# A change to a kernel

A Trainium2 kernel in raw Bass for eight cores. Each change is traced through the code before it is run; then its result is given, and at the end why.

## The inputs

From the reference program:

~~~python
kernel_name = 'mk_adj_preln_d2_adj_r2_20bb8a'
~~~

The reference program's inputs, by name, type and shape, before any split over the cores:

~~~text
x: float32 [8, 1024, 128]
adj: float32 [1024, 1024]
L0_gnn_Ws: float32 [3, 128, 128]
L0_gnn_bias: float32 [128]
L1_gnn_weight_1: float32 [128, 128, 7]
~~~

## The kernel

This version passes the check below.

~~~python
from contextlib import ExitStack
import concourse.bass as bass
from concourse import mybir
F32 = mybir.dt.float32
F16 = mybir.dt.float16
BF16 = mybir.dt.bfloat16
I32 = mybir.dt.int32
U8 = mybir.dt.uint8
ALU = mybir.AluOpType
ACT = mybir.ActivationFunctionType
AX = mybir.AxisListType
CORES = 8
P = 128
EXPONENT = 0x7F800000
ONE_ULP = 1 << 23
BIAS = 127
LEAST_DEGREE = 2.0 ** -45
PART_LOG = 14
PART = 2.0 ** PART_LOG
H_SCALE = 2.0 ** 11
ROW_ROOT = 32.5
EPS = 1e-5
SCALE_BYTE = 102.4
ROOT_BYTE = 94.9
HEAD = 5
BATCHES = ((0,), (1,), (2,), (3,), (4,), (5,), (6,), (7, 8))
def build(nc, x, adj_t, w0, bias, w1, out):
    _, M, F = x.shape
    N = M * P
    HALF = N // 2
    Q = M // 2
    with ExitStack() as ctx:
        def sb(name, shape, dt=F32):
            return ctx.enter_context(nc.sbuf_tensor(name, shape, dt))
        def sem(name):
            return ctx.enter_context(nc.semaphore(name))
        A32 = sb("A32", [P, M, M, P])
        ATh = sb("ATh", [P, M, M, P], F16)
        ATl = sb("ATl", [P, M, M, P], F16)
        AZh = sb("AZh", [P, M, P], F16)
        AZl = sb("AZl", [P, M, P], F16)
        A32z = sb("A32z", [P, P])
        x_in = sb("x_in", [P, M, F])
        xb = sb("xb", [P, M, F])
        xn = sb("xn", [P, M, F])
        x2 = sb("x2", [P, M, F])
        R0 = sb("R0", [P, M, F])
        G = sb("G", [P, M, F])
        HW = sb("HW", [P, M, 2, F])
        HV = sb("HV", [P, M, 4, F])
        XV = sb("XV", [P, M, F])
        R = sb("R", [P, M, F])
        result = sb("result", [P, M, F])
        Zh = [sb(f"Zh{i}", [P, M, F], F16) for i in range(2)]
        Zl = [sb(f"Zl{i}", [P, M, F], F16) for i in range(2)]
        hT = sb("hT", [P, N])
        hTh = sb("hTh", [P, N], F16)
        hTl = sb("hTl", [P, N], F16)
        wcat = [sb("w0_in", [P, 3, F]), sb("w1_in", [P, 7, F])]
        NB = [3, 4]
        Wh = sb("Wh", [P, NB[1] * F], F16)
        Wl = sb("Wl", [P, NB[1] * F], F16)
        bias_b = sb("bias_b", [P, F])
        ident = sb("ident", [P, P])
        ident_bf = sb("ident_bf", [P, P], BF16)
        ones_bf = sb("ones_bf", [P, P], BF16)
        ones_16 = sb("ones_16", [P, 1], F16)
        ones_rows_bf = sb("ones_rows_bf", [5, P], BF16)
        idle_src = sb("idle_src", [P, 4 * P], BF16)
        seed = sb("seed", [P, 1])
        first_root = sb("first_root", [P, 1])
        bn6 = sb("bn6", [P, M, 6])
        moments = sb("moments", [P, M, 2])
        var, sd, r0, nt, nt2, rstd, shift = (sb(n, [P, M]) for n in "var sd r0 nt nt2 rstd shift".split())
        gmax = sb("gmax", [P, M + 1])
        gmax_bf = gmax[:, :].bitcast(BF16).rearrange("p (m h) -> p m h", h=2)
        scale, back = (sb(n, [P, M + 1]) for n in "scale back".split())
        root_in, root, positive, rinv0, rinv, d0, d1, dinv, drho, dr2 = (
            sb(n, [P, M]) for n in "root_in root positive rinv0 rinv d0 d1 dinv drho dr2".split())
        zw0, zrow1, alpha0, alpha1, ev2, ev3, ev4 = (
            sb(n, [P, M]) for n in "zw0 zrow1 alpha0 alpha1 ev2 ev3 ev4".split())
        squares = sb("squares", [P, 5])
        squares_bf = squares[:, :].bitcast(BF16).rearrange("p (m h) -> p m h", h=2)
        frinv = sb("frinv", [P, 1])
        bcols, bcolp = sb("bcols", [P, 5]), sb("bcolp", [P, 5])
        bmax, bdiag, bound = sb("bmax", [5, 1]), sb("bdiag", [5, 5], BF16), sb("bound", [P, 5])
        wscale1, wback1, k0, c1k, dk = (
            sb(n, [P, 1]) for n in "wscale1 wback1 k0 c1k dk".split())
        c0, c0inv, c1, c1inv, c2, c2inv, c3, c3inv, c4, c4inv, grow, growp, growi, q2, q2p, q2i = (
            sb(n, [P, 1]) for n in
            "c0 c0inv c1 c1inv c2 c2inv c3 c3inv c4 c4inv grow growp growi q2 q2p q2i".split())
        def bank(name):
            return ctx.enter_context(nc.psum_tensor(name, [P, 512], F32))
        psY = [bank("psY0"), bank("psY1")]
        psT = [bank("psT0"), bank("psT1")]
        psW = [bank(f"psW{i}") for i in range(4)]
        Y_BANKS = (psY[0], psY[1], psW[0], psW[1], psW[2], psW[3], psT[0], psT[1])
        HW_BANKS = Y_BANKS[Q:]
        HV_BANKS = Y_BANKS[0:3]
        deg_ps = psY[0][:, 0:M]
        total_ps = psY[1][:, 0:M + 1]
        f_ps = psY[1][:, M + 1:M + 2]
        b_ps = psT[1][:, 0:P]
        x_landed = [sem(f"x_landed{a}") for a in range(2)]
        adj_landed = [sem(f"adj_landed{k}") for k in range(M)]
        (w0_landed, w1_landed, bias_landed, out_landed, consts, ident_made, dve_step, w0_ready, w1_ready,
         gram, gram_max, total, scaled, zeroed, at_hi, at_lo, at_lo_head, at_lo_last, zd_hi, zd_lo, diag_hi, diag_lo,
         ln_var, ln_sd, ln_shift, xn_first, xn_act, xn_pool, xn_dve, xT_done, hT_hi, hT_lo,
         w_hi, w_lo, w1_scaled, g_done, hw_done, hw_copied, g_copied, degrees, root_in_ready, root_ready, f_col, f_sum, z_scale,
         b_squares, b_roots, b_cols, b_row_ps, b_row, b_bc_ps, b_bound_read,
         z_hi, z_lo, y_done, r_made, r0_done, xb_done, x2_done, hv_ps, hv_copied, xv_made,
         result_made) = (sem(n) for n in """w0_landed w1_landed bias_landed out_landed consts ident_made dve_step w0_ready
         w1_ready gram gram_max total scaled zeroed at_hi at_lo at_lo_head at_lo_last zd_hi zd_lo diag_hi diag_lo
         ln_var ln_sd ln_shift xn_first xn_act xn_pool xn_dve xT_done hT_hi hT_lo
         w_hi w_lo w1_scaled g_done hw_done hw_copied g_copied degrees root_in_ready root_ready f_col f_sum z_scale
         b_squares b_roots b_cols b_row_ps b_row b_bc_ps b_bound_read
         z_hi z_lo y_done r_made r0_done xb_done x2_done hv_ps hv_copied xv_made result_made""".split())
        def half(a):
            return slice(a * HALF, (a + 1) * HALF)
        def node_tile(t):
            return slice(t * P, (t + 1) * P)
        def tiles(a):
            return range(a * Q, (a + 1) * Q)
        def in_bank(t):
            return slice((t % Q) * F, (t % Q + 1) * F)
        def g_tile(t):
            return psW[t // Q][:, in_bank(t)]
        def y_tile(p, t):
            if p == 2:
                return Y_BANKS[Q + t // 2][:, t % 2 * F:(t % 2 + 1) * F]
            return Y_BANKS[t][:, 0:F]
        def slot(r):
            return r
        def batch_of(r):
            return [i for i, b in enumerate(BATCHES) if slot(r) in b][0]
        def y_count(p, t):
            return p * M + t + 1
        def z_ready(p, k):
            return p * M + k + 1
        def r_count(p, t):
            return {0: 0, 2: M, 3: 2 * M}[p] + t + 1
        def upper_half(ap):
            return ap.bitcast(BF16).rearrange("p (i h) -> p i h", h=2)[:, :, 1]
        block = ctx.enter_context(nc.Block())
        @block.sync
        def _(sp):
            def load_block(r):
                sp.dma_start(A32[:, r, :, :].rearrange("p k i -> p (k i)"), adj_t[r]).then_inc(adj_landed[r], 16)
            sp.dma_start(x_in[:, 0:Q, :], x[:, 0:Q, :]).then_inc(x_landed[0], 16)
            sp.dma_start(x_in[:, Q:M, :], x[:, Q:M, :]).then_inc(x_landed[1], 16)
            load_block(0)
            sp.dma_start(wcat[0][:, :, :], w0).then_inc(w0_landed, 16)
            for r in range(1, M):
                load_block(r)
            sp.dma_start(wcat[1][:, :, :], w1).then_inc(w1_landed, 16)
            sp.dma_start(bias_b[:, :], bias.partition_broadcast(P)).then_inc(bias_landed, 16)
            for t in range(M):
                sp.wait_ge(result_made, t + 1)
                sp.dma_start(out[t], result[:, t, :]).then_inc(out_landed, 16)
            sp.wait_ge(out_landed, 16 * M)
        @block.gpsimd
        def _(pool):
            nc.gpsimd.memset(ident[:, :], 0.0).then_inc(ident_made, 1)
            pool.wait_ge(ident_made, 1)
            nc.gpsimd.affine_select(out=ident[:, :], in_=ident[:, :], compare_op=ALU.not_equal, fill=1.0, base=0,
                                    pattern=[[-1, P]], channel_multiplier=1).then_inc(ident_made, 1)
            def zero_diagonal(out_ap, in_ap, done):
                nc.gpsimd.affine_select(out=out_ap, in_=in_ap, compare_op=ALU.not_equal, fill=0.0, base=0,
                                        pattern=[[-1, P]], channel_multiplier=1).then_inc(done, 1)
            def zero_hi(r):
                pool.wait_ge(at_hi, r + 1)
                zero_diagonal(AZh[:, r, :], ATh[:, r, r, :], zd_hi)
            def zero_lo(r):
                pool.wait_ge(at_lo_head, r + 1)
                zero_diagonal(AZl[:, r, :], ATl[:, r, r, :], zd_lo)
            pool.wait_ge(w0_landed, 16)
            nc.gpsimd.tensor_tensor(wcat[0][:, 1, :], wcat[0][:, 1, :], wcat[0][:, 0, :], ALU.subtract).then_inc(w0_ready, 1)
            pool.wait_ge(w0_ready, 1)
            nc.gpsimd.tensor_scalar(wcat[0][:, 0, :], wcat[0][:, 0, :], 2.0, 1.0, ALU.mult, ALU.mult).then_inc(w0_ready, 1)
            for r in range(M - 1):
                zero_hi(r)
                if r == M - 3:
                    pool.wait_ge(adj_landed[M - 1], 16)
                    zero_diagonal(A32z[:, :], A32[:, M - 1, M - 1, :], zeroed)
                zero_lo(r)
            pool.wait_ge(z_lo, M)
            pool.wait_ge(w1_landed, 16)
            for k in range(3):
                nc.gpsimd.tensor_tensor(wcat[1][:, k, :], wcat[1][:, k, :], wcat[1][:, k + 4, :], ALU.add).then_inc(w1_ready, 1)
            pool.wait_ge(bias_landed, 16)
            for a in range(2):
                pool.wait_ge(x_landed[a], 16)
            for t in range(M):
                nc.gpsimd.tensor_tensor(xb[:, t, :], x_in[:, t, :], bias_b[:, :], ALU.add).then_inc(xb_done, 1)
                pool.wait_ge(xb_done, t + 1)
                pool.wait_ge(hw_copied, t // 2 + 1)
                nc.gpsimd.tensor_tensor(R0[:, t, :], xb[:, t, :], HW[:, t, 0, :], ALU.add).then_inc(r0_done, 1)
            for a in range(2):
                pool.wait_ge(ln_shift, 2 + a)
                t = tiles(a)[3]
                nc.gpsimd.tensor_scalar(xn[:, t, :], x2[:, t, :], rstd[:, t:t + 1], shift[:, t:t + 1],
                                        ALU.mult, ALU.add).then_inc(xn_pool, 1)
            for t in range(M):
                pool.wait_ge(x2_done, t + 1)
                pool.wait_ge(hv_copied, t + 1)
                nc.gpsimd.tensor_tensor(XV[:, t, :], x2[:, t, :], HV[:, t, 3, :], ALU.add).then_inc(xv_made, 1)
        @block.scalar
        def _(act):
            def deviation(call, s):
                act.wait_ge(ln_var, call + 1)
                nc.scalar.activation(sd[:, s], var[:, s], ACT.Sqrt).then_inc(ln_sd, 1)
            def normalise(call, src, ts):
                act.wait_ge(ln_shift, call + 1)
                for t in ts:
                    nc.scalar.activation(xn[:, t, :], src[:, t, :], ACT.Identity, scale=rstd[:, t:t + 1],
                                         bias=shift[:, t:t + 1]).then_inc(xn_act, 1)
            def adjacency_hi(r):
                act.wait_ge(adj_landed[r], 16)
                act.wait_ge(scaled, batch_of(r) + 1)
                if r == M - 1:
                    nc.scalar.activation(ATh[:, r, 0:r, :], A32[:, r, 0:r, :], ACT.Copy, scale=scale[:, slot(r):slot(r) + 1])
                    act.wait_ge(zeroed, 1)
                    nc.scalar.activation(AZh[:, r, :], A32z[:, :], ACT.Copy,
                                         scale=scale[:, slot(r):slot(r) + 1]).then_inc(at_hi, 1)
                else:
                    nc.scalar.activation(ATh[:, r, :, :], A32[:, r, :, :], ACT.Copy,
                                         scale=scale[:, slot(r):slot(r) + 1]).then_inc(at_hi, 1)
            def last_diagonal_hi():
                r = M - 1
                nc.scalar.activation(ATh[:, r, r, :], A32[:, r, r, :], ACT.Copy,
                                     scale=scale[:, slot(r):slot(r) + 1]).then_inc(diag_hi, 1)
            def transposed(call, ps):
                act.wait_ge(xT_done, call + 1)
                nc.scalar.activation(hT[:, half(call)], ps[:, :], ACT.Relu, scale=1 / H_SCALE).then_inc(hT_hi, 1)
            def transposed_hi(call, ps):
                act.wait_ge(xT_done, call + 1)
                nc.scalar.activation(hTh[:, half(call % 2)], ps[:, :], ACT.Relu).then_inc(hT_hi, 1)
            def weights_hi():
                act.wait_ge(w1_scaled, 1)
                act.wait_ge(w1_ready, 3)
                nc.scalar.activation(Wh[:, :], wcat[1][:, 0:NB[1], :].rearrange("p k o -> p (k o)"), ACT.Copy,
                                     scale=wscale1[:, :]).then_inc(w_hi, 1)
            def split_hi(p, k, src, s):
                nc.scalar.activation(Zh[p % 2][:, k, :], src, ACT.Copy, scale=s).then_inc(z_hi, 1)
            def g_to_sbuf(a):
                act.wait_ge(g_done, (a + 1) * Q)
                nc.scalar.activation(G[:, a * Q:(a + 1) * Q, :].rearrange("p t f -> p (t f)"), psW[a][:, :],
                                     ACT.Copy).then_inc(g_copied, 1)
            def hw_to_sbuf(i):
                act.wait_ge(hw_done, i + 1)
                ps = HW_BANKS[i][:, :].rearrange("p (t w f) -> p t w f", t=2, w=2)
                nc.scalar.activation(HW[:, 2 * i:2 * i + 2, :, :], ps, ACT.Copy).then_inc(hw_copied, 1)
            def hv_to_sbuf(t):
                act.wait_ge(hv_ps, t + 1)
                nc.scalar.activation(HV[:, t, :, :].rearrange("p v f -> p (v f)"), HV_BANKS[t % 3][:, :], ACT.Copy,
                                     scale=wback1[:, :]).then_inc(hv_copied, 1)
            act.wait_ge(consts, 7)
            nc.scalar.activation(first_root[:, :], seed[:, :], ACT.Sqrt)
            act.wait_ge(ident_made, 2)
            nc.scalar.activation(ident_bf[:, :], ident[:, :], ACT.Copy).then_inc(ident_made, 1)
            deviation(0, slice(0, M))
            adjacency_hi(0)
            normalise(0, x_in, range(3, 6))
            adjacency_hi(1)
            transposed(0, psW[2])
            adjacency_hi(2)
            normalise(0, x_in, range(6, 7))
            adjacency_hi(3)
            normalise(0, x_in, range(7, M))
            adjacency_hi(4)
            transposed(1, psW[3])
            adjacency_hi(5)
            adjacency_hi(6)
            adjacency_hi(7)
            g_to_sbuf(0)
            g_to_sbuf(1)
            last_diagonal_hi()
            act.wait_ge(root_in_ready, 1)
            nc.scalar.activation(root[:, :], root_in[:, :], ACT.Sqrt).then_inc(root_ready, 1)
            act.wait_ge(z_scale, 1)
            for k in range(M):
                act.wait_ge(g_copied, k // Q + 1)
                split_hi(0, k, G[:, k, :], zw0[:, k:k + 1])
            for i in range(Q):
                hw_to_sbuf(i)
            act.wait_ge(b_squares, 1)
            nc.scalar.activation(bcols[:, :], squares[:, :], ACT.Sqrt).then_inc(b_roots, 1)
            act.wait_ge(z_scale, 2)
            for t in range(M):
                act.wait_ge(r_made, r_count(0, t))
                split_hi(1, t, R[:, t, :], zrow1[:, t:t + 1])
                if t == Q - 1:
                    weights_hi()
            deviation(1, slice(0, Q))
            normalise(1, x2, tiles(0)[:1])
            transposed_hi(2, psW[0])
            act.wait_ge(z_scale, 3)
            hv_to_sbuf(0)
            deviation(2, slice(Q, M))
            act.wait_ge(hv_copied, 1)
            split_hi(2, 0, HV[:, 0, 0, :], c2[:, :])
            hv_to_sbuf(1)
            normalise(2, x2, tiles(1)[:1])
            act.wait_ge(hv_copied, 2)
            split_hi(2, 1, HV[:, 1, 0, :], c2[:, :])
            for t in range(2, M):
                hv_to_sbuf(t)
                act.wait_ge(hv_copied, t + 1)
                split_hi(2, t, HV[:, t, 0, :], c2[:, :])
                if t == 2:
                    transposed_hi(3, psW[1])
            for p, s in ((3, c3), (4, c4)):
                for t in range(M):
                    act.wait_ge(r_made, r_count(p - 1, t))
                    split_hi(p, t, R[:, t, :], s[:, :])
        @block.tensor
        def _(pe):
            def norm_transposes(call, ps):
                for t in tiles(call % 2):
                    last = nc.tensor.transpose(ps[:, in_bank(t)], xn[:, t, :], ident[:, :])
                last.then_inc(xT_done, 1)
            def gram_of(blocks, ps):
                for i, b in enumerate(blocks):
                    last = nc.tensor.matmul(ps, upper_half(b), upper_half(b), start=(i == 0), stop=(i == len(blocks) - 1))
                return last
            def gram_bank(s):
                b = [i for i, batch in enumerate(BATCHES) if s in batch][0]
                i = BATCHES[b].index(s)
                return psT[b % 2][:, i * P:(i + 1) * P]
            def adjacency_gram(r):
                pe.wait_ge(adj_landed[r], 16)
                gram_of([A32[:, r, k, :] for k in range(M)], gram_bank(slot(r))).then_inc(gram, 1)
            def batch_total(b):
                pe.wait_ge(gram_max, b + 1)
                if b > 0:
                    pe.wait_ge(scaled, b)
                s = slice(BATCHES[b][0], BATCHES[b][-1] + 1)
                nc.tensor.matmul(total_ps[:, s], ones_bf[:, :], gmax_bf[:, s, 1], start=True, stop=True).then_inc(total, 1)
            def state_weights(out_ps, t, blocks):
                pe.wait_ge(hT_hi, t // Q + 1)
                return nc.tensor.matmul(out_ps, hT[:, node_tile(t)], wcat[0][:, blocks, :].rearrange("p k o -> p (k o)"),
                                        start=True, stop=True)
            def split_degrees(r):
                others = [k for k in range(M) if k != r]
                pe.wait_ge(at_hi, r + 1)
                for k in others:
                    nc.tensor.matmul(deg_ps[:, r:r + 1], ATh[:, r, k, :], ones_16[:, :], start=(k == others[0]), stop=False)
                if r < M - 1:
                    pe.wait_ge(zd_hi, r + 1)
                nc.tensor.matmul(deg_ps[:, r:r + 1], AZh[:, r, :], ones_16[:, :], start=False, stop=False)
                if r < M - 1:
                    pe.wait_ge(zd_lo, r + 1)
                else:
                    pe.wait_ge(at_lo_last, 1)
                nc.tensor.matmul(deg_ps[:, r:r + 1], AZl[:, r, :], ones_16[:, :], start=False, stop=False)
                pe.wait_ge(at_lo, r + 1)
                for k in others:
                    last = nc.tensor.matmul(deg_ps[:, r:r + 1], ATl[:, r, k, :], ones_16[:, :], start=False,
                                            stop=(k == others[-1]))
                last.then_inc(degrees, 1)
            def keep_clock_up(ps, n):
                for _ in range(n):
                    nc.tensor.matmul(ps[:, :], ident_bf[:, :], idle_src[:, :], start=True, stop=True)
            def first_products(t):
                state_weights(g_tile(t), t, slice(0, 1)).then_inc(g_done, 1)
            def second_product(t):
                return state_weights(HW_BANKS[t // 2][:, t % 2 * 2 * F:(t % 2 + 1) * 2 * F], t, slice(1, 3))
            def second_products(i):
                second_product(2 * i)
                second_product(2 * i + 1).then_inc(hw_done, 1)
            def adjacency(p, t, k):
                if p < 2 and k == t:
                    return AZh[:, t, :], AZl[:, t, :]
                return ATh[:, t, k, :], ATl[:, t, k, :]
            def bank_free(p, t):
                if p == 0:
                    if t in (2, 3):
                        pe.wait_ge(g_copied, 2)
                    elif t >= Q:
                        pe.wait_ge(hw_copied, t - Q + 1)
                    if t == M - 1:
                        pe.wait_ge(b_bound_read, 1)
                elif p == 1:
                    pe.wait_ge(r_made, r_count(0, t))
                elif p == 2:
                    if t % 2 == 0:
                        pe.wait_ge(x2_done, t // 2 + Q + 1)
                elif p == 3:
                    if t < Q:
                        pe.wait_ge(hv_copied, M)
                        pe.wait_ge(hT_lo, 2)
                    else:
                        pe.wait_ge(r_made, r_count(2, (t - Q) * 2 + 1))
                else:
                    pe.wait_ge(r_made, r_count(3, t))
            def product(p, t, ks):
                z, zl = Zh[p % 2], Zl[p % 2]
                if ks[0] == 0:
                    bank_free(p, t)
                if p == 0 and ks[0] == 0:
                    pe.wait_ge(at_hi, t + 1)
                    pe.wait_ge(at_lo, t + 1)
                    pe.wait_ge(zd_hi, min(t + 1, M - 1))
                    pe.wait_ge(zd_lo, min(t + 1, M - 1))
                for k in ks:
                    first = k == 0 and (p != 2 or t % 2 == 0)
                    h, l = adjacency(p, t, k)
                    pe.wait_ge(z_hi, z_ready(p, k))
                    nc.tensor.matmul(y_tile(p, t), h, z[:, k, :], start=first, stop=False)
                    nc.tensor.matmul(y_tile(p, t), l, z[:, k, :], start=False, stop=False)
                    pe.wait_ge(z_lo, z_ready(p, k))
                    last = nc.tensor.matmul(y_tile(p, t), h, zl[:, k, :], start=False,
                                            stop=(k == M - 1 and (p != 2 or t % 2 == 1)))
                    if k == M - 1:
                        last.then_inc(y_done, 1)
            def hv_high_products(t):
                if t >= 3:
                    pe.wait_ge(hv_copied, t - 2)
                pe.wait_ge(w_lo, 1)
                pe.wait_ge(hT_hi, t // Q + 3)
                h, ps = hTh[:, node_tile(t)], HV_BANKS[t % 3][:, :]
                nc.tensor.matmul(ps, h, Wh[:, :], start=True, stop=False)
                nc.tensor.matmul(ps, h, Wl[:, :], start=False, stop=False)
            def hv_low_products(t):
                pe.wait_ge(hT_lo, t // Q + 1)
                nc.tensor.matmul(HV_BANKS[t % 3][:, :], hTl[:, node_tile(t)], Wh[:, :], start=False,
                                 stop=True).then_inc(hv_ps, 1)
            def hv_products(t):
                hv_high_products(t)
                hv_low_products(t)
            def column_of_product(k):
                for t in range(M):
                    if k == 0:
                        bank_free(2, t)
                    h, l = adjacency(2, t, k)
                    pe.wait_ge(z_hi, z_ready(2, k))
                    nc.tensor.matmul(y_tile(2, t), h, Zh[0][:, k, :], start=(k == 0 and t % 2 == 0), stop=False)
                    nc.tensor.matmul(y_tile(2, t), l, Zh[0][:, k, :], start=False, stop=False)
                for t in range(M):
                    h, l = adjacency(2, t, k)
                    pe.wait_ge(z_lo, z_ready(2, k))
                    nc.tensor.matmul(y_tile(2, t), h, Zl[0][:, k, :], start=False, stop=False)
            pe.wait_ge(ident_made, 3)
            pe.wait_ge(consts, 7)
            keep_clock_up(psW[0], 16)
            adjacency_gram(0)
            keep_clock_up(psW[0], 2)
            batch_total(0)
            keep_clock_up(psW[0], 4)
            adjacency_gram(1)
            keep_clock_up(psW[0], 3)
            batch_total(1)
            pe.wait_ge(xn_first, 1)
            pe.wait_ge(xn_act, 1)
            norm_transposes(0, psW[2])
            keep_clock_up(psW[0], 1)
            adjacency_gram(2)
            keep_clock_up(psW[0], 2)
            batch_total(2)
            keep_clock_up(psW[0], 2)
            pe.wait_ge(w0_ready, 2)
            first_products(0)
            adjacency_gram(3)
            split_degrees(0)
            batch_total(3)
            first_products(1)
            adjacency_gram(4)
            split_degrees(1)
            batch_total(4)
            first_products(2)
            first_products(3)
            adjacency_gram(5)
            pe.wait_ge(xn_act, 5)
            norm_transposes(1, psW[3])
            batch_total(5)
            split_degrees(2)
            adjacency_gram(6)
            gram_of([wcat[0][:, i, :] for i in range(NB[0])], gram_bank(M)).then_inc(gram, 1)
            split_degrees(3)
            batch_total(6)
            second_product(0)
            adjacency_gram(7)
            split_degrees(4)
            first_products(4)
            batch_total(7)
            first_products(5)
            first_products(6)
            first_products(7)
            split_degrees(5)
            second_product(1).then_inc(hw_done, 1)
            second_product(2)
            split_degrees(6)
            second_product(3).then_inc(hw_done, 1)
            split_degrees(7)
            second_product(4)
            second_product(5).then_inc(hw_done, 1)
            pe.wait_ge(f_col, 1)
            nc.tensor.matmul(f_ps, ones_bf[:, :], squares_bf[:, 1:2, 1], start=True, stop=True).then_inc(f_sum, 1)
            second_product(6)
            for t in (0, 1):
                product(0, t, [0])
            second_product(7).then_inc(hw_done, 1)
            for k in range(1, M):
                for t in (0, 1):
                    product(0, t, [k])
            product(0, 2, range(M))
            pe.wait_ge(hw_copied, Q)
            pe.wait_ge(w1_ready, 3)
            gram_of([wcat[1][:, i, :] for i in range(NB[1])], b_ps).then_inc(gram, 1)
            product(0, 3, range(M))
            pe.wait_ge(b_cols, 1)
            nc.tensor.matmul(b_ps[0:5, :], upper_half(bcolp[:, :]), ident_bf[:, :], start=True,
                             stop=True).then_inc(b_row_ps, 1)
            product(0, 4, range(M))
            pe.wait_ge(b_row, 1)
            nc.tensor.matmul(b_ps[:, 0:5], ones_rows_bf[:, :], bdiag[:, :], start=True, stop=True).then_inc(b_bc_ps, 1)
            product(0, 5, range(M))
            product(0, 6, range(M))
            product(0, 7, range(M))
            def product_behind(p, head, last):
                for k in range(M):
                    for t in range(head):
                        product(p, t, [k])
                for t in range(head, last):
                    product(p, t, range(M))
            product_behind(1, 3, M - 1)
            pe.wait_ge(xn_act, M - 2)
            pe.wait_ge(xn_dve, 1)
            pe.wait_ge(xn_pool, 1)
            norm_transposes(2, psW[0])
            product(1, M - 1, range(M))
            pe.wait_ge(diag_lo, 1)
            hv_high_products(0)
            hv_high_products(1)
            hv_low_products(0)
            hv_low_products(1)
            hv_products(2)
            hv_products(3)
            column_of_product(0)
            pe.wait_ge(xn_act, M - 1)
            pe.wait_ge(xn_dve, 2)
            pe.wait_ge(xn_pool, 2)
            norm_transposes(3, psW[1])
            column_of_product(1)
            column_of_product(2)
            hv_products(4)
            hv_products(5)
            hv_products(6)
            column_of_product(3)
            hv_products(7)
            column_of_product(4)
            for t in range(M):
                product(2, t, range(Q + 1, M))
            product_behind(3, 4, M)
            product_behind(4, 4, M)
        @block.vector
        def _(dve):
            steps = [0]
            def step(instruction):
                instruction.then_inc(dve_step, 1)
                steps[0] += 1
                return steps[0]
            def tile_statistics(t, src, made=0):
                if made:
                    dve.wait_ge(x2_done, made)
                return step(nc.vector.bn_stats(bn6[:, t, :], src[:, t, :]))
            def norm_variance(ts, statistics):
                for t, n in zip(ts, statistics):
                    dve.wait_ge(dve_step, n)
                    last = nc.vector.bn_aggr(moments[:, t, :], bn6[:, t, :])
                dve.wait_ge(dve_step, step(last))
                s = slice(ts[0], ts[-1] + 1)
                nc.vector.tensor_scalar(var[:, s], moments[:, s, 1], EPS, None, ALU.add).then_inc(ln_var, 1)
            def norm_factors(call, s):
                dve.wait_ge(ln_sd, call + 1)
                n = step(nc.vector.reciprocal(r0[:, s], sd[:, s]))
                dve.wait_ge(dve_step, n)
                n = step(nc.vector.tensor_tensor(nt[:, s], r0[:, s], var[:, s], ALU.mult))
                dve.wait_ge(dve_step, n)
                n = step(nc.vector.scalar_tensor_tensor(nt2[:, s], nt[:, s], -0.5 * H_SCALE, r0[:, s], ALU.mult, ALU.mult))
                dve.wait_ge(dve_step, n)
                n = step(nc.vector.scalar_tensor_tensor(rstd[:, s], nt2[:, s], 1.5 * H_SCALE, r0[:, s], ALU.add, ALU.mult))
                dve.wait_ge(dve_step, n)
                nc.vector.scalar_tensor_tensor(shift[:, s], moments[:, s, 0], -1.0, rstd[:, s], ALU.mult,
                                               ALU.mult).then_inc(ln_shift, 1)
            def normalise(src, ts, done=xn_dve):
                for t in ts:
                    last = nc.vector.tensor_scalar(xn[:, t, :], src[:, t, :], moments[:, t, 0:1], rstd[:, t:t + 1],
                                                   ALU.subtract, ALU.mult)
                last.then_inc(done, 1)
            def transposed_lo(call, ps):
                h = half(call % 2)
                dve.wait_ge(hT_hi, call + 1)
                nc.vector.scalar_tensor_tensor(hTl[:, h], ps[:, :], 0.0, hTh[:, h], ALU.max, ALU.subtract).then_inc(hT_lo, 1)
            def power_of_two(out_ap, in_ap):
                return step(nc.vector.tensor_scalar(out_ap.bitcast(I32), in_ap.bitcast(I32), EXPONENT, None, ALU.bitwise_and))
            def inverse_power(out_ap, pow_ap, log):
                return nc.vector.tensor_scalar(out_ap.bitcast(I32), pow_ap.bitcast(I32), -1.0,
                                               float((2 * BIAS + log) * ONE_ULP), ALU.mult, ALU.add)
            def root_byte(out_ap, in_ap, byte):
                top = out_ap.bitcast(U8).rearrange("p (m b) -> p m b", b=4)[:, :, 3]
                return nc.vector.tensor_scalar(top, in_ap.bitcast(I32), -(2.0 ** -25), byte, ALU.mult, ALU.add)
            def batch_maximum(b):
                dve.wait_ge(gram, sum(len(batch) for batch in BATCHES[:b + 1]))
                n = len(BATCHES[b])
                s = slice(BATCHES[b][0], BATCHES[b][-1] + 1)
                nc.vector.tensor_reduce(gmax[:, s], psT[b % 2][:, 0:n * P].rearrange("p (m i) -> p m i", m=n), AX.X,
                                        ALU.max).then_inc(gram_max, 1)
            def batch_scale(b):
                dve.wait_ge(total, b + 1)
                s = slice(BATCHES[b][0], BATCHES[b][-1] + 1)
                root_byte(scale[:, s], total_ps[:, s], SCALE_BYTE).then_inc(scaled, 1)
            def head_tiles(r):
                return slice(0, HEAD) if r < HEAD else slice(M - HEAD, M)
            def rest_tiles(r):
                return slice(HEAD, M) if r < HEAD else slice(0, M - HEAD)
            def low_part(r, ks):
                dve.wait_ge(at_hi, r + 1)
                return nc.vector.scalar_tensor_tensor(ATl[:, r, ks, :], A32[:, r, ks, :], scale[:, slot(r):slot(r) + 1],
                                                      ATh[:, r, ks, :], ALU.mult, ALU.subtract)
            def adjacency_lo_head(r):
                low_part(r, head_tiles(r)).then_inc(at_lo_head, 1)
            def adjacency_lo_rest(r):
                low_part(r, rest_tiles(r)).then_inc(at_lo, 1)
            def last_adjacency_lo():
                r = M - 1
                dve.wait_ge(at_hi, r + 1)
                nc.vector.scalar_tensor_tensor(AZl[:, r, :], A32z[:, :], scale[:, slot(r):slot(r) + 1], AZh[:, r, :], ALU.mult,
                                               ALU.subtract).then_inc(at_lo_last, 1)
                low_part(r, slice(0, r)).then_inc(at_lo, 1)
            def last_diagonal_lo():
                r = M - 1
                dve.wait_ge(diag_hi, 1)
                low_part(r, slice(r, M)).then_inc(diag_lo, 1)
            def weights_lo():
                dve.wait_ge(w_hi, 1)
                nc.vector.scalar_tensor_tensor(Wl[:, :], wcat[1][:, 0:NB[1], :].rearrange("p k o -> p (k o)"), wscale1[:, :],
                                               Wh[:, :], ALU.mult, ALU.subtract).then_inc(w_lo, 1)
            def split_lo(p, k, src, s):
                nc.vector.scalar_tensor_tensor(Zl[p % 2][:, k, :], src, s, Zh[p % 2][:, k, :], ALU.mult,
                                               ALU.subtract).then_inc(z_lo, 1)
            nc.vector.memset(seed[:, :], 1.0).then_inc(consts, 1)
            nc.vector.memset(scale[:, :], 0.0).then_inc(consts, 1)
            nc.vector.memset(frinv[:, :], 0.0).then_inc(consts, 1)
            nc.vector.memset(ones_bf[:, :], 1.0).then_inc(consts, 1)
            nc.vector.memset(ones_16[:, :], 1.0).then_inc(consts, 1)
            nc.vector.memset(ones_rows_bf[:, :], 1.0).then_inc(consts, 1)
            nc.vector.memset(idle_src[:, :], 0.0).then_inc(consts, 1)
            dve.wait_ge(x_landed[0], 16)
            statistics = [tile_statistics(t, x_in) for t in tiles(0)]
            dve.wait_ge(x_landed[1], 16)
            statistics += [tile_statistics(t, x_in) for t in tiles(1)]
            norm_variance(range(M), statistics)
            batch_maximum(0)
            dve.wait_ge(consts, 7)
            batch_scale(0)
            norm_factors(0, slice(0, M))
            dve.wait_ge(ln_shift, 1)
            normalise(x_in, range(0, 3), xn_first)
            batch_maximum(1)
            batch_scale(1)
            adjacency_lo_head(0)
            batch_maximum(2)
            adjacency_lo_rest(0)
            batch_scale(2)
            adjacency_lo_head(1)
            batch_maximum(3)
            adjacency_lo_rest(1)
            batch_scale(3)
            adjacency_lo_head(2)
            batch_maximum(4)
            adjacency_lo_rest(2)
            batch_scale(4)
            adjacency_lo_head(3)
            batch_maximum(5)
            adjacency_lo_rest(3)
            batch_scale(5)
            adjacency_lo_head(4)
            batch_maximum(6)
            adjacency_lo_rest(4)
            batch_scale(6)
            adjacency_lo_head(5)
            batch_maximum(7)
            adjacency_lo_rest(5)
            batch_scale(7)
            adjacency_lo_head(6)
            adjacency_lo_rest(6)
            dve.wait_ge(scaled, len(BATCHES))
            n_back = step(inverse_power(back[:, :], scale[:, :], 0))
            n_k0 = step(nc.vector.tensor_scalar(k0[:, :], scale[:, M:M + 1], 1 / 16, 2.0 ** 40, ALU.mult, ALU.min))
            last_adjacency_lo()
            dve.wait_ge(degrees, M)
            dve.wait_ge(dve_step, n_back)
            nc.vector.scalar_tensor_tensor(root_in[:, :], deg_ps, LEAST_DEGREE, back[:, 0:M], ALU.max,
                                           ALU.mult).then_inc(root_in_ready, 1)
            n_pos = step(nc.vector.tensor_scalar(positive[:, :], deg_ps, 0.0, None, ALU.is_gt))
            dve.wait_ge(root_in_ready, 1)
            n_inv = step(nc.vector.reciprocal(rinv0[:, :], root_in[:, :]))
            dve.wait_ge(dve_step, n_inv)
            n_rinv = step(nc.vector.tensor_tensor(rinv[:, :], rinv0[:, :], positive[:, :], ALU.mult))
            dve.wait_ge(dve_step, n_rinv)
            nc.vector.tensor_reduce(squares[:, 1:2], rinv[:, :], AX.X, ALU.max).then_inc(f_col, 1)
            dve.wait_ge(root_ready, 1)
            n = step(nc.vector.tensor_tensor(d0[:, :], root[:, :], rinv[:, :], ALU.mult))
            dve.wait_ge(dve_step, n)
            n = step(nc.vector.scalar_tensor_tensor(d1[:, :], root[:, :], -0.5, d0[:, :], ALU.mult, ALU.mult))
            dve.wait_ge(dve_step, n)
            step(nc.vector.scalar_tensor_tensor(dinv[:, :], d1[:, :], 1.5, d0[:, :], ALU.add, ALU.mult))
            dve.wait_ge(f_sum, 1)
            n_f = step(root_byte(frinv[:, :], f_ps, ROOT_BYTE))
            dve.wait_ge(dve_step, n_f)
            dve.wait_ge(dve_step, n_k0)
            nc.vector.tensor_scalar(zw0[:, :], dinv[:, :], frinv[:, :], k0[:, :], ALU.mult, ALU.mult).then_inc(z_scale, 1)
            for k in range(M):
                dve.wait_ge(z_hi, z_ready(0, k))
                split_lo(0, k, G[:, k, :], zw0[:, k:k + 1])
            n_c0 = step(nc.vector.tensor_scalar(c0[:, :], frinv[:, :], k0[:, :], None, ALU.mult))
            n_2 = step(nc.vector.tensor_tensor(drho[:, :], rinv[:, :], gmax[:, 0:M], ALU.mult))
            nc.vector.tensor_reduce(squares[:, 0:1], gmax[:, 0:M], AX.X, ALU.max)
            nc.vector.tensor_scalar(squares[:, 4:5], gmax[:, M:M + 1], 1.0, None, ALU.mult)
            dve.wait_ge(dve_step, n_c0)
            n_c0 = step(inverse_power(c0inv[:, :], c0[:, :], 0))
            dve.wait_ge(dve_step, n_2)
            n_2 = step(nc.vector.tensor_tensor(dr2[:, :], drho[:, :], rinv[:, :], ALU.mult))
            dve.wait_ge(dve_step, n_2)
            n_sq = step(nc.vector.tensor_reduce(squares[:, 2:3], dr2[:, :], AX.X, ALU.max))
            dve.wait_ge(dve_step, n_c0)
            n_alpha = step(nc.vector.scalar_tensor_tensor(alpha0[:, :], dinv[:, :], c0inv[:, :], back[:, 0:M],
                                                          ALU.mult, ALU.mult))
            dve.wait_ge(dve_step, n_alpha)
            def first_sum(t):
                dve.wait_ge(y_done, t + 1)
                dve.wait_ge(hw_copied, t // 2 + 1)
                nc.vector.scalar_tensor_tensor(R[:, t, :], y_tile(0, t), alpha0[:, t:t + 1], HW[:, t, 1, :],
                                               ALU.mult, ALU.subtract).then_inc(r_made, 1)
            def first_lo(t):
                dve.wait_ge(r_made, r_count(0, t))
                dve.wait_ge(z_hi, z_ready(1, t))
                split_lo(1, t, R[:, t, :], zrow1[:, t:t + 1])
            last_diagonal_lo()
            first_sum(0)
            first_sum(1)
            dve.wait_ge(gram, M + 2)
            dve.wait_ge(dve_step, n_sq)
            nc.vector.tensor_reduce(squares[:, 3:4], b_ps, AX.X, ALU.max).then_inc(b_squares, 1)
            first_sum(2)
            dve.wait_ge(b_roots, 1)
            nc.vector.tensor_scalar(bcolp[:, :].bitcast(I32), bcols[:, :].bitcast(I32), EXPONENT, None,
                                    ALU.bitwise_and).then_inc(b_cols, 1)
            dve.wait_ge(b_row_ps, 1)
            n = step(nc.vector.tensor_reduce(bmax[:, :], b_ps[0:5, :], AX.X, ALU.max))
            dve.wait_ge(dve_step, n)
            nc.vector.tensor_scalar(bdiag[:, :], ident_bf[0:5, 0:5], bmax[:, :], None, ALU.mult).then_inc(b_row, 1)
            first_sum(3)
            dve.wait_ge(b_bc_ps, 1)
            nc.vector.tensor_scalar(bound[:, :], b_ps[:, 0:5], 2.0, 2.0 ** -50, ALU.mult, ALU.max).then_inc(b_bound_read, 1)
            dve.wait_ge(b_bound_read, 1)
            n = step(nc.vector.tensor_scalar(grow[:, :], bound[:, 2:3], ROW_ROOT, 1.0, ALU.mult, ALU.add))
            n_dk = step(nc.vector.tensor_scalar(dk[:, :], bound[:, 1:2], bound[:, 4:5], None, ALU.mult))
            n_w = step(inverse_power(wscale1[:, :], bound[:, 3:4], PART_LOG + 1))
            dve.wait_ge(dve_step, n)
            n = power_of_two(growp[:, :], grow[:, :])
            dve.wait_ge(dve_step, n_dk)
            n_2 = step(inverse_power(c1k[:, :], dk[:, :], PART_LOG - 2))
            dve.wait_ge(dve_step, n)
            n = step(inverse_power(growi[:, :], growp[:, :], -1))
            dve.wait_ge(dve_step, n_2)
            dve.wait_ge(dve_step, n)
            n = step(nc.vector.tensor_scalar(c1[:, :], c1k[:, :], growi[:, :], None, ALU.mult))
            dve.wait_ge(dve_step, n)
            nc.vector.tensor_scalar(zrow1[:, :], dinv[:, :], c1[:, :], None, ALU.mult).then_inc(z_scale, 1)
            n_c1 = step(inverse_power(c1inv[:, :], c1[:, :], 0))
            nc.vector.tensor_scalar(wback1[:, :], bound[:, 3:4], 0.5 / (PART * H_SCALE), None, ALU.mult)
            dve.wait_ge(dve_step, n_w)
            nc.vector.tensor_scalar(q2[:, :], bound[:, 0:1], ROW_ROOT, 1.0, ALU.mult, ALU.add).then_inc(w1_scaled, 1)
            n = step(nc.vector.tensor_scalar(c2inv[:, :], bound[:, 3:4], 4 / PART, None, ALU.mult))
            dve.wait_ge(w1_scaled, 1)
            n_q = power_of_two(q2p[:, :], q2[:, :])
            dve.wait_ge(dve_step, n_c1)
            n_alpha = step(nc.vector.scalar_tensor_tensor(alpha1[:, :], dinv[:, :], c1inv[:, :], back[:, 0:M],
                                                          ALU.mult, ALU.mult))
            dve.wait_ge(dve_step, n)
            n = step(inverse_power(c2[:, :], c2inv[:, :], 0))
            nc.vector.tensor_scalar(ev2[:, :], back[:, 0:M], c2inv[:, :], None, ALU.mult)
            dve.wait_ge(dve_step, n_q)
            n_q = step(inverse_power(q2i[:, :], q2p[:, :], -1))
            n_3 = step(nc.vector.tensor_scalar(c3inv[:, :], c2inv[:, :], q2p[:, :], 2.0, ALU.mult, ALU.mult))
            dve.wait_ge(dve_step, n)
            dve.wait_ge(dve_step, n_q)
            n = step(nc.vector.tensor_scalar(c3[:, :], c2[:, :], q2i[:, :], None, ALU.mult))
            dve.wait_ge(dve_step, n_3)
            n_4 = step(nc.vector.tensor_scalar(c4inv[:, :], c3inv[:, :], q2p[:, :], 2.0, ALU.mult, ALU.mult))
            nc.vector.tensor_scalar(ev3[:, :], back[:, 0:M], c3inv[:, :], None, ALU.mult)
            dve.wait_ge(dve_step, n)
            nc.vector.tensor_scalar(c4[:, :], c3[:, :], q2i[:, :], None, ALU.mult).then_inc(z_scale, 1)
            dve.wait_ge(dve_step, n_4)
            n_ev = step(nc.vector.tensor_scalar(ev4[:, :], back[:, 0:M], c4inv[:, :], None, ALU.mult))
            for t in range(4):
                first_lo(t)
            first_sum(4)
            first_sum(5)
            for t in range(4, 6):
                first_lo(t)
            first_sum(6)
            first_sum(7)
            for t in range(6, M):
                first_lo(t)
            weights_lo()
            def second_state(t):
                dve.wait_ge(y_done, y_count(1, t))
                dve.wait_ge(r0_done, t + 1)
                nc.vector.scalar_tensor_tensor(x2[:, t, :], y_tile(1, t), alpha1[:, t:t + 1], R0[:, t, :],
                                               ALU.mult, ALU.add).then_inc(x2_done, 1)
                return tile_statistics(t, x2, t + 1)
            def hv_lo(t):
                dve.wait_ge(hv_copied, t + 1)
                dve.wait_ge(z_hi, z_ready(2, t))
                split_lo(2, t, HV[:, t, 0, :], c2[:, :])
            dve.wait_ge(dve_step, n_alpha)
            norm_variance(tiles(0), [second_state(t) for t in tiles(0)])
            norm_factors(1, slice(0, Q))
            normalise(x2, tiles(0)[1:3])
            statistics = [second_state(t) for t in tiles(1)[:3]]
            transposed_lo(2, psW[0])
            statistics += [second_state(t) for t in tiles(1)[3:]]
            norm_variance(tiles(1), statistics)
            norm_factors(2, slice(Q, M))
            dve.wait_ge(z_scale, 3)
            hv_lo(0)
            normalise(x2, tiles(1)[1:3])
            hv_lo(1)
            hv_lo(2)
            transposed_lo(3, psW[1])
            for t in range(3, M):
                hv_lo(t)
            dve.wait_ge(dve_step, n_ev)
            for p, v, ev, s in ((2, 1, ev2, c3), (3, 2, ev3, c4)):
                for t in range(M):
                    dve.wait_ge(y_done, y_count(p, t // 2 * 2 + 1 if p == 2 else t))
                    nc.vector.scalar_tensor_tensor(R[:, t, :], y_tile(p, t), ev[:, t:t + 1], HV[:, t, v, :], ALU.mult,
                                                   ALU.add).then_inc(r_made, 1)
                    if t > 0:
                        dve.wait_ge(z_hi, z_ready(p + 1, t - 1))
                        split_lo(p + 1, t - 1, R[:, t - 1, :], s[:, :])
                dve.wait_ge(z_hi, z_ready(p + 1, M - 1))
                split_lo(p + 1, M - 1, R[:, M - 1, :], s[:, :])
            for t in range(M):
                dve.wait_ge(y_done, y_count(4, t))
                dve.wait_ge(xv_made, t + 1)
                nc.vector.scalar_tensor_tensor(result[:, t, :], y_tile(4, t), ev4[:, t:t + 1], XV[:, t, :], ALU.mult,
                                               ALU.add).then_inc(result_made, 1)
_INS = ["x", "adj", "L0_gnn_Ws", "L0_gnn_bias", "L1_gnn_weight_1"]
def kernel(**inputs):
    import numpy as _np
    import concourse.bacc as _bacc
    from concourse import mybir as _mybir
    from concourse.bass_utils import run_bass_kernel_spmd as _run
    nc = _bacc.Bacc("TRN2", target_bir_lowering=False, num_devices=1)
    a = {n: _np.asarray(inputs[n]) for n in _INS}
    B, N, F = a["x"].shape
    M = N // P
    a["x"] = a["x"].reshape(B, M, P, F).transpose(0, 2, 1, 3)
    a["adj"] = a["adj"].reshape(M, P, M, P).transpose(0, 3, 2, 1)
    a["L0_gnn_Ws"] = a["L0_gnn_Ws"][[2, 0, 1]].transpose(1, 0, 2)
    a["L1_gnn_weight_1"] = a["L1_gnn_weight_1"].transpose(0, 2, 1)[:, [3, 2, 1, 0, 6, 5, 4]]
    a = {n: _np.ascontiguousarray(v) for n, v in a.items()}
    args = []
    for name in _INS:
        shape = a[name].shape[1:] if name == "x" else a[name].shape
        args.append(nc.dram_tensor(f"in_{name}_dram", shape, _mybir.dt.from_np(a[name].dtype), kind="ExternalInput").ap())
    args.append(nc.dram_tensor("out_0_dram", (M, P, F), _mybir.dt.float32, kind="ExternalOutput").ap())
    build(nc, *args)
    maps = [{f"in_{n}_dram": a[n][c] if n == "x" else a[n] for n in _INS} for c in range(CORES)]
    r = _run(nc, maps, core_ids=list(range(CORES)))
    return _np.stack([r.results[c]["out_0_dram"].reshape(N, F) for c in range(CORES)])
~~~

## The check

Each version is built for the chip and then run in the instruction-level simulator with its race detector on. The run must end, and the outputs must be finite and agree with the reference within bounds. A version can fail by a data race, a semaphore race, a deadlock, NaN or inf, wrong values, a read of memory that it has not written, or a refusal by the build. The simulator fills memory that was never written with NaN and refuses most reads of bytes that still belong to an earlier tile.

## Change 1, to the kernel above

~~~diff
--- before.py
+++ after.py
@@ -150,8 +150,12 @@
             sp.dma_start(x_in[:, Q:M, :], x[:, Q:M, :]).then_inc(x_landed[1], 16)
             load_block(0)
             sp.dma_start(wcat[0][:, :, :], w0).then_inc(w0_landed, 16)
-            for r in range(1, M):
+            for r in range(1, M - 2):
                 load_block(r)
+            for r in (M - 2, M - 1):
+                for a in range(2):
+                    sp.dma_start(A32[:, r, a * Q:(a + 1) * Q, :].rearrange("p k i -> p (k i)"),
+                                 adj_t[r][:, a * Q:(a + 1) * Q, :].rearrange("p k i -> p (k i)")).then_inc(adj_landed[r], 16)
             sp.dma_start(wcat[1][:, :, :], w1).then_inc(w1_landed, 16)
             sp.dma_start(bias_b[:, :], bias.partition_broadcast(P)).then_inc(bias_landed, 16)
             for t in range(M):
@@ -180,7 +184,7 @@
             for r in range(M - 1):
                 zero_hi(r)
                 if r == M - 3:
-                    pool.wait_ge(adj_landed[M - 1], 16)
+                    pool.wait_ge(adj_landed[M - 1], 32)
                     zero_diagonal(A32z[:, :], A32[:, M - 1, M - 1, :], zeroed)
                 zero_lo(r)
             pool.wait_ge(z_lo, M)
@@ -215,7 +219,7 @@
                     nc.scalar.activation(xn[:, t, :], src[:, t, :], ACT.Identity, scale=rstd[:, t:t + 1],
                                          bias=shift[:, t:t + 1]).then_inc(xn_act, 1)
             def adjacency_hi(r):
-                act.wait_ge(adj_landed[r], 16)
+                act.wait_ge(adj_landed[r], 32 if r >= M - 2 else 16)
                 act.wait_ge(scaled, batch_of(r) + 1)
                 if r == M - 1:
                     nc.scalar.activation(ATh[:, r, 0:r, :], A32[:, r, 0:r, :], ACT.Copy, scale=scale[:, slot(r):slot(r) + 1])
@@ -328,8 +332,14 @@
                 i = BATCHES[b].index(s)
                 return psT[b % 2][:, i * P:(i + 1) * P]
             def adjacency_gram(r):
+                ps = gram_bank(slot(r))
                 pe.wait_ge(adj_landed[r], 16)
-                gram_of([A32[:, r, k, :] for k in range(M)], gram_bank(slot(r))).then_inc(gram, 1)
+                for k in range(M):
+                    if k == Q and r >= M - 2:
+                        pe.wait_ge(adj_landed[r], 32)
+                    b = upper_half(A32[:, r, k, :])
+                    last = nc.tensor.matmul(ps, b, b, start=(k == 0), stop=(k == M - 1))
+                last.then_inc(gram, 1)
             def batch_total(b):
                 pe.wait_ge(gram_max, b + 1)
                 if b > 0:
~~~

### Trace

1. The hunks, in order.
 - sync queue: `load_block` now covers r = 1..M-3. Row blocks r = M-2 and M-1 are each loaded by two DMAs into `A32[:, r, 0:Q, :]` and `A32[:, r, Q:M, :]`. Both carry `.then_inc(adj_landed[r], 16)`.
 - gpsimd: the wait before `zero_diagonal(A32z...)` rises from 16 to 32 on `adj_landed[M - 1]`.
 - scalar: `adjacency_hi` waits for 32 when r >= M-2, otherwise for 16.
 - tensor: `adjacency_gram` writes its matmul loop inline. It keeps `wait_ge(adj_landed[r], 16)` at the front and adds `wait_ge(adj_landed[r], 32)` before k = Q for the last two blocks. It writes `gram_bank(slot(r))` in psT and increments `gram`.

2. Shapes of the new DMAs. The bank layout gives M = 8: `HW_BANKS = Y_BANKS[Q:]` is used for Q banks out of eight, and the text has BATCHES over nine slots. So Q = 4. `a["adj"]` has shape (8, 128, 8, 128), and `adj_t[r]` is [128, 8, 128]. The slice `[:, a*4:(a+1)*4, :]` is [128, 4, 128]. The 4 × 128 elements are adjacent within each partition's row, so the merge "p k i -> p (k i)" gives [128, 512] on the DRAM side. The destination slice merges to [128, 512] as well. Both are fp32, 2 KiB per partition, inside `A32`. The two halves are disjoint and together fill the block. Shapes, bounds and the DMA queue are legal, and no space is added.

3. Coverage of rows. r = 0 comes from `load_block(0)`, r = 1..5 from the shortened loop, and r = 6 and 7 from the new loop. Every row is written exactly once. Final counts are 16 on `adj_landed[0..5]` and 32 on `adj_landed[6]` and `[7]`. Nothing waits above those totals, so none of these waits is a deadlock.

4. The gpsimd wait. `A32[:, 7, 7, :]` lies in the second half of row 7. The wait for 32 needs every increment of both DMAs, because 32 is all that is ever posted. The read is therefore ordered behind both halves, whichever finishes first. This place is sound.

5. The scalar waits. For r = 6 and 7, `32 if r >= M - 2 else 16` asks for the full total, then reads the whole row (r = 6) or `A32[:, 7, 0:7, :]` and later `A32[:, 7, 7, :]` (r = 7). VectorE's `low_part` reads `A32` only behind `at_hi`, which follows that wait. For r = 7, `last_diagonal_lo` is behind `diag_hi`, later on the same scalar queue. These readers are covered.

6. The matmul loop as arithmetic. At r = 0 the loop runs k = 0..7 with start at k = 0 and stop at k = 7, the same sequence as `gram_of` produced; the condition `k == Q and r >= M - 2` is false. At r = 5 it is again the old sequence behind one full DMA of 16. At r = 6, k = 0..3 run after count 16, a wait for 32 comes before k = 4, and k = 4..7 finish the group. `upper_half` is applied once per operand as before. Batch 6 uses psT[0] at offset 0, and batch 7 (slots 7 and 8) uses psT[1] at offsets 0 and 128. Slot 8 still goes through `gram_of`, which keeps its definition.
 Pausing inside an open accumulation group does not matter by itself: no other tensor instruction is placed between k = 3 and k = 4 on that queue, so the group's bits are not cleared.

7. What does count 16 on `adj_landed[6]` mean? The sync engine issues both halves of row 6 back to back with no wait between them:
 `sp.dma_start(A32[:, 6, 0:4, :]...).then_inc(adj_landed[6], 16)`
 `sp.dma_start(A32[:, 6, 4:8, :]...).then_inc(adj_landed[6], 16)`
 Both are in flight together. The Trainium skill, in "DMA: Bandwidth & Descriptors", says a DMA's 16 is made of +1 posts from up to 16 engines that finish independently, and that with two DMAs sharing a semaphore a wait for the first 16 can pass before the first has landed, since the second one's early completions fill the count. It asks for one semaphore per in-flight slot.
 With 128 partitions k is 16 for each half. A reachable state is 10 posts from the first half and 6 from the second: the value is 16, the wait passes, and up to six engines' partitions of `A32[:, 6, 0:4, :]` are still unwritten.

8. Does any other line order the first half before k = 0? Order on the sync queue is issue order only. The same page states that completion is not FIFO per issuing engine and that two DMAs through the same engine are not ordered in their writes. On one SDMA engine the semaphore write is strongly ordered behind that engine's earlier writes, but that says nothing across 16 engines, so the combined count 16 still mixes. Before `adjacency_gram(6)` the PE queue runs `split_degrees(2)`, `batch_total(5)` and earlier work, which wait on rows up to 5, on scales and on transposed data. None depends on the first half of row 6. The scalar wait for 32 on row 6 sits in `adjacency_hi(6)`, which additionally needs `scaled` at 7, hence the gram of row 6, so it comes after and orders nothing before. Row 7 is the same: batch 7's gram precedes its scale, and the gpsimd wait for 32 is tied to PE only through the later `zeroed`, `zd_lo` and `at_hi` chains.
 `zd_lo` for r = 5 does follow the pool's wait for 32 on row 7, because `zero_lo(5)` sits after it. PE's wait for that count is in `split_degrees(5)`, after `adjacency_gram(7)`. So that does not order the gram either.

9. Comparison with the other multi-DMA semaphore. `out_landed` receives 8 DMAs but is awaited only at 16*M, the full total, which no subset can meet. `x_landed` keeps one semaphore per half. The wait for 16 on a semaphore that two unordered DMAs drive to 32 is new in this change.

10. Weighing. Shapes, totals, the accumulation group and all waits for 32 hold. The wait `pe.wait_ge(adj_landed[r], 16)` for r = 6 and 7 can be met by increments of either DMA, with neither issued behind the other's completion. That ambiguity exists on every schedule because the two DMAs have no ordering between them. Its consequence, a matmul read of `A32[:, 6, 0:4, :]` unordered with the DMA write, is a data race that follows from it. The wait on the semaphore is met first, so the forecast is a semaphore race at row 6's gram.

Verdict before the run: it fails with a semaphore race (chance of passing: 8 in 100).

### Result

The version failed with a semaphore race.

~~~text
SemaphoreRace: PE (I-556) waits for semaphore $108 adj_landed6 >= 16, which can be met by SP (I-61) (incremented it to 16) and also by SP (I-62) (incremented it to 32): on hardware the wait may pass after either.
~~~

## Trying a fix

Step 7 found this fault: I-61 and I-62 are row 6's two half loads, which raise adj_landed6 to 16 and 32 unordered, so PE's wait for 16 at I-556 names neither. Row 7 has the same slip. Each second half needs its own semaphore, and whole-row readers both.

~~~diff
--- before.py
+++ after.py
@@ -104,4 +104,5 @@
         x_landed = [sem(f"x_landed{a}") for a in range(2)]
         adj_landed = [sem(f"adj_landed{k}") for k in range(M)]
+        adj_rest = {k: sem(f"adj_rest{k}") for k in (M - 2, M - 1)}
         (w0_landed, w1_landed, bias_landed, out_landed, consts, ident_made, dve_step, w0_ready, w1_ready,
          gram, gram_max, total, scaled, zeroed, at_hi, at_lo, at_lo_head, at_lo_last, zd_hi, zd_lo, diag_hi, diag_lo,
@@ -156,5 +157,6 @@
                 for a in range(2):
                     sp.dma_start(A32[:, r, a * Q:(a + 1) * Q, :].rearrange("p k i -> p (k i)"),
-                                 adj_t[r][:, a * Q:(a + 1) * Q, :].rearrange("p k i -> p (k i)")).then_inc(adj_landed[r], 16)
+                                 adj_t[r][:, a * Q:(a + 1) * Q, :].rearrange("p k i -> p (k i)")).then_inc(
+                                     (adj_landed if a == 0 else adj_rest)[r], 16)
             sp.dma_start(wcat[1][:, :, :], w1).then_inc(w1_landed, 16)
             sp.dma_start(bias_b[:, :], bias.partition_broadcast(P)).then_inc(bias_landed, 16)
@@ -185,5 +187,5 @@
                 zero_hi(r)
                 if r == M - 3:
-                    pool.wait_ge(adj_landed[M - 1], 32)
+                    pool.wait_ge(adj_rest[M - 1], 16)
                     zero_diagonal(A32z[:, :], A32[:, M - 1, M - 1, :], zeroed)
                 zero_lo(r)
@@ -220,5 +222,7 @@
                                          bias=shift[:, t:t + 1]).then_inc(xn_act, 1)
             def adjacency_hi(r):
-                act.wait_ge(adj_landed[r], 32 if r >= M - 2 else 16)
+                act.wait_ge(adj_landed[r], 16)
+                if r >= M - 2:
+                    act.wait_ge(adj_rest[r], 16)
                 act.wait_ge(scaled, batch_of(r) + 1)
                 if r == M - 1:
@@ -337,5 +341,5 @@
                 for k in range(M):
                     if k == Q and r >= M - 2:
-                        pe.wait_ge(adj_landed[r], 32)
+                        pe.wait_ge(adj_rest[r], 16)
                     b = upper_half(A32[:, r, k, :])
                     last = nc.tensor.matmul(ps, b, b, start=(k == 0), stop=(k == M - 1))
~~~

Each load semaphore now has one DMA and a final count of 16, so every wait for 16 names one half. PE waits for the second half before k = Q, ScalarE waits for both, and VectorE follows through at_hi. The pool reads only A32[:, 7, 7, :], in the second half. Two more semaphores are used; the name adj_landed6 at $108 leaves room below 256. The remaining risk is a fault hidden behind the first, which looks small. Chance of passing: 93 in 100.

The patched version passed the check.

The run confirms that the patched version passes; it was not run on a chip. The patch cures the fault: PE's first matmuls of rows 6 and 7 wait for exactly the half they read. Both split loads and the early start stay, so nothing of the change is given up. ScalarE's two waits add no order, since `scaled` already follows the gram. The pool and ScalarE hunks were not tested alone. No other place needs mending.

## Why change 1 failed

A wait for part of a shared total names no DMA when nothing orders the DMAs that raise it. The rule comes from the message, and the Trainium skill, "DMA: Bandwidth & Descriptors", supports it. Before the change one whole-row DMA per `adj_landed[r]` made 16 the full total.

A chip would be at risk too: PE could read `A32[:, 6, 0:4, :]` before it lands (not run).

The trace in hindsight. Steps 7 and 8 decided it. Two statements in step 8 are false. One is that the scalar wait for 32 "comes after" the gram. In `adjacency_hi` that wait is printed before `act.wait_ge(scaled, batch_of(r) + 1)`, so it can pass before the gram; only the activations come after. The conclusion stands, since ScalarE signals PE nothing from that wait until `at_hi`. The other is that the pool's wait for row 7 is tied to PE "only" through `zeroed`, `zd_lo` and `at_hi`: `zero_hi(6)` follows it too, and PE waits for its `zd_hi` in `split_degrees(6)`. That is also after `adjacency_gram(7)`, so it orders nothing before the gram. The result settles that the shared count is reported first, as a semaphore race. The data race of step 10 was not reported; the patched version lacks it, because `adj_landed[r]` now counts the first half alone.

To carry over. When one DMA is split into several that increment the same semaphore, check every wait below their full total: unless the DMAs that such a wait does not count are issued after the wait, or after the DMAs that it counts have landed, a partial count does not say which piece landed.
